# A change to a kernel

A Trainium2 kernel in raw Bass. Each change is traced through the code before it is run; then its result is given, and at the end why.

## The inputs

From the reference program:

~~~python
kernel_name = 'mk_flamingo_gated_d4_seqx_r8_a27d3c'
~~~

The reference program's inputs, by name, type and shape:

~~~text
x: float32 [32, 128, 128]
ctx_1024: float32 [32, 128, 128]
mask_BxSxS2_ff0: float32 [32, 128, 128]
mask_BxS2_ik0: int32 [32, 128]
g_xattn: float32 [4]
g_ffn: float32 [4]
L0_xattn_wq: float32 [128, 128]
L0_xattn_bq: float32 [128]
L0_xattn_wk: float32 [128, 128]
L0_xattn_bk: float32 [128]
L0_xattn_wv: float32 [128, 128]
L0_xattn_bv: float32 [128]
L0_xattn_wo: float32 [128, 128]
L0_xattn_bo: float32 [128]
L0_ffn_w1: float32 [512, 128]
L0_ffn_w2: float32 [128, 512]
L1_ffn_w_gate: float32 [512, 128]
L1_ffn_w_up: float32 [512, 128]
L1_ffn_w_down: float32 [128, 512]
L2_xattn_w_q: float32 [128, 128]
L2_xattn_w_kv: float32 [128, 16]
L2_xattn_w_concat: float32 [128, 128]
L2_ffn_switch_w: float32 [128, 8]
L2_ffn_switch_b: float32 [8]
L2_ffn_w1: float32 [8, 128, 512]
L2_ffn_b1: float32 [8, 512]
L2_ffn_w2: float32 [8, 512, 128]
L2_ffn_b2: float32 [8, 128]
L3_xattn_WQ: float32 [128, 128]
L3_xattn_WK: float32 [128, 128]
L3_xattn_WV: float32 [128, 128]
L3_xattn_WO: float32 [128, 128]
L3_ffn_W_exp: float32 [128, 512]
L3_ffn_b_exp: float32 [512]
L3_ffn_up_weights: float32 [9, 256, 2, 2]
L3_ffn_up_bias: float32 [512]
L3_ffn_down_weights: float32 [9, 256, 2, 2]
L3_ffn_W_con: float32 [512, 128]
L3_ffn_b_con: float32 [128]
L3_ffn_down_bias: float32 [128]
~~~

## The kernel

This version passes the check below. Parts that the changes do not touch are left out, as marked.

~~~python
from contextlib import ExitStack
import concourse.bass as bass
from concourse import mybir
ALU = mybir.AluOpType
ACT = mybir.ActivationFunctionType
AX = mybir.AxisListType
F32 = mybir.dt.float32
BF16 = mybir.dt.bfloat16
F16 = mybir.dt.float16
I32 = mybir.dt.int32
P = 128
NT = 32
NH, DH = 16, 8
NG, HG = 4, 4
NPART = 3
HR = 32
QT = 4
NQ = NT // QT
NP = NT // 2
HID = 512
NC = HID // P
NE = 8
NS = NT + NE
GC = 8
RW = P + 1
REGION = NT * P
ROWS = NE * REGION + NE * P
RING = 8
ROUTE_RING = 16
STAGES = 9
EPS = 1e-5
MAGIC = 1.5 * 2.0 ** 23
HALF_ZERO = 1536.0
TO_HALF = MAGIC + 0x6600
QMAX = 127.0
NEG = -1e9
SCORE_SCALE = DH ** -0.5
L1_SCALE = P ** -0.5
LOOP_FROM = 4
LAST_PHASE = "F3"
ORDER = ["L0", "F0", "L1", "F1", "L2", "F2", "L3", "F3"]
def gated_layers(nc, A, out, q_scratch, v_scratch, o_scratch, slot_in, slot_out):
    phases = ORDER[:ORDER.index(LAST_PHASE) + 1]
    ctx = ExitStack()
    with ctx:
        def sb(name, shape, dt=F32):
            return ctx.enter_context(nc.sbuf_tensor(name, shape, dt))
        def sem(name):
            return ctx.enter_context(nc.semaphore(name))
        bank_pair = [ctx.enter_context(nc.psum_tensor(f"bank{2 * i}{2 * i + 1}", [P, 2, 512], F32)) for i in range(4)]
        bank = [bank_pair[i // 2][:, i % 2, :] for i in range(8)]
        x = sb("x", [P, NT * P])
        context = sb("context", [P, NT * P])
        contextT = sb("contextT", [P, NT * P])
# ... lines 55 to 57 left out
        stats = sb("stats", [P, NT, 6])
        mean = sb("mean", [P, NT])
        rstd = sb("rstd", [P, NT])
        shift = sb("shift", [P, NT])
        var_a = sb("var_a", [P, NT])
        var_b = sb("var_b", [P, NT])
# ... lines 64 to 74 left out
        l0_T = sb("l0_T", [P, 4, P])
# ... lines 76 to 78 left out
        bk_row = sb("bk_row", [P, P])
# ... lines 80 to 124 left out
        q_all = sb("q_all", [P, 2, QT * P])
        k_all = sb("k_all", [P, 2, QT * P])
# ... lines 127 to 137 left out
        VALS = 2 * QT
        VW = 32
# ... lines 140 to 159 left out
        at = ROUTE_RING * RW
# ... lines 161 to 172 left out
                           .rearrange("p (s e) -> p s e", e=NE - 1) for i in range(2))
        hot = sb("hot", [P, 2, QT, NE], BF16)
        starts_0 = sb("starts_0", [P, NE])
        minus_half = sb("minus_half", [P, 2 * QT])
        twice_mean = sb("twice_mean", [P, 2 * QT])
        spread = sb("spread", [P, 2 * QT])
        expert_no = sb("expert_no", [P, NE])
        gate = sb("gate", [P, NT])
        earlier = sb("earlier", [P, P], BF16)
# ... lines 182 to 194 left out
        expert_rows = nc.dram_tensor("expert_rows", (ROWS, RW), F32).ap()
        token_rows = nc.dram_tensor("token_rows", (1 + NT * P + NS * P, P), F32).ap()
# ... lines 197 to 212 left out
        def S(name):
            name = shared_name(name)[0]
            if name not in s:
                s[name] = sem(name)
            return s[name]
        def wait(eng, name, value):
            if not isinstance(value, int) or value > 0:
                eng.wait_ge(S(name), value + shared_name(name)[1])
                if not isinstance(value, int) and eng.engine in (nc.sync.engine, nc.gpsimd.engine):
                    eng.sem_inc(S("sp_passed" if eng.engine == nc.sync.engine else "pool_passed"), 1)
        def up_to(value, most):
            return min(value, most) if isinstance(value, int) else value
        def live(u, n=NT):
            return not isinstance(u, int) or 0 <= u < n
        def each_tile(eng, body, lead=1, tail=1, n=NT, loop_from=LOOP_FROM):
            for t in range(-lead, loop_from):
                body(t, t % 2)
            loop_to = n - max(2, 2 * ((lead + 1) // 2))
            with eng.Fori(loop_from, loop_to - 1, 2) as i:
                body(i, 0)
                body(i + 1, 1)
            for t in range(loop_to, n + tail):
                body(t, t % 2)
        def tile_of(buf, t):
            return buf[:, bass.ds(t * P, P)]
        def column(buf, t):
            return buf[:, bass.ds(t, 1)]
        def over_blocks(ap, n):
            return ap.unsqueeze(1).broadcast_to([ap.shape[0], n, ap.shape[1]])
        ATT = {"L0": dict(number=0, gate=0, lag=4), "L2": dict(number=1, gate=2, lag=2),
               "L3": dict(number=2, gate=3, lag=2)}
        SPLIT_BY_POOL = ("L0", "L3")
        STATS_BEFORE = {"L2": 5, "L3": 7}
        NORMS = {"L2": 4, "L3": 5}
        X_LEAD = 10
        R_XT, R_HOT, R_RANK, R_ROW = 7, 10, 11, 12
        PROJECT = 10
        def iterations(layer):
            return range(-1 - PROJECT if layer == "L0" else -X_LEAD, NT + (R_ROW - QT + 1 if layer == "L2" else ATT[layer]["lag"]))
        def quad_done(t, after):
            return (t - after) // QT if (t - after) % QT == 0 and 0 <= (t - after) // QT < NQ else None
        def quad(t, lead):
            return (t + lead) // QT if (t + lead) % QT == 0 and 0 <= t + lead < NT else None
        def past(eng, name, n):
            if n > 0:
                eng.wait_ge(S(name), n)
        def bit_pairs(layer):
            return NP if layer == "F1" else 0
        def low_halves(ap):
            return ap.bitcast(F16).rearrange("p (f two) -> p two f", two=2)[:, 0, :]
        SET_IDENT, SET_VALS = 5, 9
        block = ctx.enter_context(nc.Block())
        @block.sync
        def _(sp):
            tok = "b s d -> s b d"
            for i, name in enumerate(("L0_xattn_wq", "L0_xattn_wk", "L0_xattn_wv", "L0_xattn_wo")):
                sp.dma_start(l0_nat[:, i, :], A[name]).then_inc(S("w_l0"), 16)
            for c in range(4):
                b = slice(8 * c, 8 * c + 8)
                sp.dma_start(x[:, 1024 * c:1024 * c + 1024].rearrange("p (b d) -> p b d", d=P),
                             A["x"][b].rearrange(tok)).then_inc(S(f"chunk_in{c}"), 16)
                sp.dma_start(context[:, 1024 * c:1024 * c + 1024].rearrange("p (b d) -> p b d", d=P),
                             A["ctx_1024"][b].rearrange(tok)).then_inc(S(f"ctx_in_o_back{c}"), 16)
            def row(name):
                return A[name].unsqueeze(0).broadcast_to([P, A[name].shape[0]])
            def later_weights():
                for n in range(2):
                    sp.wait_ge(S(f"q_out_slot_in{n}"), 16 * NQ // 2)
                sp.dma_start(quant_src[:, 0, :].rearrange("p (c d) -> p c d", d=P),
                             A["L0_ffn_w1"].rearrange("(c p) d -> p c d", p=P)).then_inc(S("w_f0"), 16)
                sp.dma_start(quant_src[:, 2, :], A["L0_ffn_w2"]).then_inc(S("w_f0"), 16)
                sp.dma_start(l2_wq[:, :], A["L2_xattn_w_q"]).then_inc(S("w_att"), 16)
                for i in range(2):
                    sp.dma_start(l2_wkv[:, i, :].rearrange("p (h d) -> p h d", d=DH),
                                 A["L2_xattn_w_kv"][:, i * DH:(i + 1) * DH].unsqueeze(1).broadcast_to([P, NH, DH])
                                 ).then_inc(S("w_att"), 16)
                sp.dma_start(l2_wo[:, :], A["L2_xattn_w_concat"]).then_inc(S("w_att"), 16)
                sp.dma_start(l3_wq[:, :], A["L3_xattn_WQ"]).then_inc(S("w_att"), 16)
                sp.dma_start(l3_wkv[:, 0, :], A["L3_xattn_WK"]).then_inc(S("w_att"), 16)
                sp.dma_start(l3_wkv[:, 1, :], A["L3_xattn_WV"]).then_inc(S("w_att"), 16)
                sp.dma_start(l3_wo[:, :], A["L3_xattn_WO"]).then_inc(S("w_att"), 16)
                sp.dma_start(switch_w[:, :], A["L2_ffn_switch_w"]).then_inc(S("w_moe"), 16)
                sp.dma_start(switch_b[:, :], row("L2_ffn_switch_b")).then_inc(S("w_moe"), 16)
                sp.dma_start(moe_b1n[:, :], A["L2_ffn_b1"].rearrange("e (c p) -> (e c) p", p=P)).then_inc(S("w_moe"), 16)
                sp.dma_start(moe_b2_rows[:, :], A["L2_ffn_b2"].rearrange("e d -> (e d)").unsqueeze(0)
                             .broadcast_to([P, NE * P])).then_inc(S("w_moe"), 16)
                sp.dma_start(con_bias[:, 0, :], row("L3_ffn_b_con")).then_inc(S("w_con"), 16)
                sp.dma_start(con_bias[:, 1, :], row("L3_ffn_down_bias")).then_inc(S("w_con"), 16)
                sp.dma_start(up_row[:, :], A["L3_ffn_up_bias"].unsqueeze(0)).then_inc(S("w_con"), 16)
                sp.dma_start(bf_up[:, 0, 0, :], A["L3_ffn_W_exp"]).then_inc(S("w_f3"), 16)
                sp.dma_start(bf_up[:, 0, 1, :], row("L3_ffn_b_exp")).then_inc(S("w_f3"), 16)
                sp.dma_start(mask_nat[:, :], A["mask_BxS2_ik0"]).then_inc(S("keep_in"), 16)
            def l0_rows():
                for t in iterations("L0"):
# ... lines 307 to 313 left out
                    if live(u):
                        wait(sp, f"L0_oo{u % 2}", 16 * (u // 2 + 1))
                        past(sp, "t_ot", u - 3)
                        sp.dma_start(o_back[:, u % 4, :], o_scratch[u].rearrange("h (r c) d -> (h r) (c d)", r=8)
                                     ).then_inc(S(f"ctx_in_o_back{u % 4}"), 16)
                    c = quad(t, 8)
                    if c is not None:
                        past(sp, "t_xt", c)
                        sp.wait_ge(S(f"q_out_slot_in{c % 2}"), 16 * (c // 2 + 1))
                        sp.dma_start(xn_quad[:, :, :].rearrange("i j (h d) -> i (j h) d", d=DH),
# ... lines 324 to 346 left out
            sp.dma_start(add_mask[:, :].rearrange("p (b d) -> p b d", d=P),
                         A["mask_BxSxS2_ff0"].rearrange(tok)).then_inc(S("mask_in"), 16)
            sp.dma_start(moe_w2[:, :, :, :].rearrange("p e c d -> p (e c) d"),
                         A["L2_ffn_w2"].rearrange("e (c p) d -> p (e c) d", p=P)).then_inc(S("w_exp"), 16)
# ... lines 351 to 391 left out
            def store(t, p):
                u = t - 1
                if live(u):
                    wait(sp, done, u + 1 + before)
                    sp.dma_start(out[bass.ds(u, 1)].rearrange("u s d -> (u s) d"),
                                 tile_of(x, u)).then_inc(S("stored"), 16)
# ... lines 398 to 400 left out
        def _(pool):
            n_set = 0
            def const(ins):
                nonlocal n_set
                n_set += 1
                ins.then_inc(S("pool_set"), 1)
            def settle():
                pool.wait_ge(S("pool_set"), n_set)
# ... lines 409 to 423 left out
            assert n_set == SET_VALS
            pool.memset(minus_half[:, :], -0.5).then_inc(S("pool_link"), 1)
            pool.memset(zeros[:, :], 0.0).then_inc(S("zero_set"), 1)
            pool.iota(slot_no[:, :], [[1, NS]], base=0, channel_multiplier=0,
# ... lines 428 to 434 left out
            pool.iota(starts_0[:, :], [[REGION, NE]], base=0, channel_multiplier=0,
                      allow_small_or_imprecise_dtypes=True).then_inc(S("fut"), 1)
            n_link = 1
            def link(ins):
                nonlocal n_link
                n_link += 1
                ins.then_inc(S("pool_link"), 1)
                pool.wait_ge(S("pool_link"), n_link)
            def norm_of(first, n):
                at, mean2, diff2 = slice(first, first + n), twice_mean[:, 0:n], spread[:, 0:n]
                link(pool.tensor_tensor(var_b[:, at], stats[:, at, 1], stats[:, at, 4], ALU.subtract))
                link(pool.tensor_tensor(diff2, var_b[:, at], var_b[:, at], ALU.mult))
                link(pool.tensor_tensor(var_a[:, at], stats[:, at, 2], stats[:, at, 5], ALU.add))
                link(pool.tensor_scalar(var_a[:, at], var_a[:, at], 4.0 / P, 4.0 * EPS, ALU.mult, ALU.add))
                link(pool.tensor_tensor(var_b[:, at], var_a[:, at], diff2, ALU.add))
                link(pool.tensor_tensor(var_a[:, at], var_b[:, at], minus_half[:, 0:n], ALU.pow))
                link(pool.tensor_scalar(rstd[:, at], var_a[:, at], 2.0, 0.0, ALU.mult, ALU.add))
                link(pool.tensor_tensor(mean2, stats[:, at, 1], stats[:, at, 4], ALU.add))
                link(pool.tensor_scalar(mean2, mean2, -1.0, 0.0, ALU.mult, ALU.add))
                link(pool.tensor_tensor(shift[:, at], mean2, var_a[:, at], ALU.mult))
            for c in range(4):
                pool.wait_ge(S("stats"), 2 * QT * (c + 1))
                norm_of(2 * QT * c, 2 * QT)
                pool.sem_inc(S("a_norm"), 1)
            pool.wait_ge(S("bo"), 1)
            pool.wait_ge(S("a_xn"), NQ)
            pool.tensor_tensor(x[:, :].rearrange("p (t d) -> p t d", d=P),
                               x[:, :].rearrange("p (t d) -> p t d", d=P), over_blocks(bo_row[:, :], NT),
                               ALU.add).then_inc(S("x_bo"), 1)
            def butterfly_weights(n):
                src = A["L3_ffn_up_weights"][n] if n < STAGES else A["L3_ffn_down_weights"][2 * STAGES - 1 - n]
                pool.dma_start(bf_w[:, n % 2, :],
                               src.rearrange("k i j -> (k i j)").unsqueeze(0).broadcast_to([P, 1024])
                               ).then_inc(S(f"bf_in{n % 2}"), 16)
            def butterfly_step(k):
# ... lines 470 to 474 left out
                def half(b, h):
                    if up:
                        return bf_up[:, b].rearrange("p m (n two s) -> p two m n s", two=2, s=w_n)[:, h]
                    return bf_dn[:, b].rearrange("p (n two s) -> p two n s", two=2, s=w_n)[:, h]
                def tmp(j):
                    if up:
                        return bf_t[:, j, :].rearrange("p (m n s) -> p m n s", m=2, s=w_n)
                    return bf_t[:, j, 0:HID // 2].rearrange("p (n s) -> p n s", s=w_n)
# ... lines 483 to 489 left out
                else:
                    if i == 4:
                        pool.wait_ge(S("bf_step"), 6 * n + 4)
                    first = 2 * (i - 4)
                    pool.tensor_tensor(half(dst, i - 4), tmp(first), tmp(first + 1), ALU.add).then_inc(S("bf_step"), 1)
                if i == 5 and n + 2 < 2 * STAGES:
                    pool.wait_ge(S("bf_step"), 6 * n + 6)
# ... lines 497 to 526 left out
                def norm_of_quad(c):
                    pool.wait_ge(S("stats"), NT * 5 + QT * (c + 1))
                    norm_of(QT * c, QT)
                    past(pool, f"scattered_{c % 4}", 16 * QT * (c // 4))
                    for w in range(QT * c, QT * c + QT):
                        pool.tensor_scalar(ring[:, w % ROUTE_RING, 0:P], tile_of(x, w), rstd[:, w:w + 1], shift[:, w:w + 1],
                                           ALU.mult, ALU.add).then_inc(S("R_xn"), 1)
                def rows_of_quad(c):
                    pool.wait_ge(S("R_cnt"), c + 1)
                    first = starts_0[:, :] if c == 0 else starts[:, QT, :]
                    link(pool.tensor_copy(starts[:, 0, :], first))
                    for j in range(QT):
                        link(pool.tensor_tensor(starts[:, j + 1, :], starts[:, j, :], ranks[:, c % 2, 1, j, :], ALU.add))
                    link(pool.tensor_tensor(dest[:, c % 2, :, :], ranks[:, c % 2, 0, :, :], starts[:, 0:QT, :], ALU.add))
                    link(pool.tensor_tensor(dest[:, c % 2, :, :], dest[:, c % 2, :, :], hot[:, c % 2, :, :], ALU.mult))
                    pool.sem_inc(S("R_start"), 1)
                def scatter(c):
                    if c == 0:
                        pool.wait_ge(S("zeroed"), 16 * NE)
                    first = c % 4 * QT
                    past(pool, f"scattered_{c % 4}", 16 * QT * (c // 4))
                    link(pool.iota(ring[:, first:first + QT, P:RW], [[P, QT], [1, 1]], base=1 + QT * P * c,
                                   channel_multiplier=1, allow_small_or_imprecise_dtypes=True))
                    pool.wait_ge(S("R_dest"), c + 1)
                    for t in range(QT * c, QT * c + QT):
                        pool.indirect_dma_start(
                            out=expert_rows, out_offset=bass.IndirectOffsetOnAxis(ap=dest_int[:, t:t + 1], axis=0),
                            in_=ring[:, t % ROUTE_RING, :], in_offset=None).then_inc(S(f"scattered_{c % 4}"), 16)
# ... lines 555 to 570 left out
        def _(act):
            def row(name):
                return A[name].unsqueeze(0).broadcast_to([P, A[name].shape[0]])
# ... lines 574 to 577 left out
            act.dma_start(bo_row[:, :], row("L0_xattn_bo")).then_inc(S("bias_in"), 16)
            act.dma_start(bk_row[:, :], row("L0_xattn_bk")).then_inc(S("bias_in"), 16)
            act.wait_ge(S("gates_in"), 32)
            act.activation(tgate[:, :], gates[:, :], ACT.Tanh).then_inc(S("tgate"), 1)
            def root(n):
                act.wait_ge(S("var"), n - 1)
                act.activation(var_a[:, :], var_b[:, :], ACT.Sqrt).then_inc(S("std"), 1)
            def project(c):
                n = c + 1
                if live(n, NQ):
                    act.wait_ge(S("a_norm"), n // 2 + 1)
                    past(act, "a_xt", n - 1)
                    for j in range(QT):
                        u = QT * n + j
                        m = act.activation(xn_ahead[:, n % 2, j, :], tile_of(x, u), ACT.Identity,
                                           bias=shift[:, u:u + 1], scale=rstd[:, u:u + 1])
                    m.then_inc(S("a_xn"), 1)
                if live(c, NQ):
                    act.wait_ge(S("a_xt"), c + 1)
                    past(act, "a_qp", 2 * (c - 1))
                    act.activation(xnT_ahead[:, c % 2, :], bank[c % 2], ACT.Copy).then_inc(S("a_xe"), 1)
            def attention(layer):
                number, own, lag = ATT[layer]["number"], layer != "L0", ATT[layer]["lag"]
                tiles, quads = number * NT, number * NQ
                own_quads = quads - NQ
# ... lines 603 to 606 left out
                def exponentials(u, g):
                    act.wait_ge(S("t_s2"), 2 * (tiles + u) + g + 1)
                    past(act, "t_pv", 2 * (tiles + u - 1) + g + 1)
                    act.activation(probs[:, 2 * g:2 * g + 2, :, :].rearrange("k g i q -> k (g i q)"),
                                   bank_pair[1][:, :, :].rearrange("k g f -> k (g f)"),
                                   ACT.Exp).then_inc(S("t_ex"), 1)
                def one_head_keys(c, i):
                    if i == 0:
                        past(act, "t_s1", 2 * (tiles + QT * (c - 1)))
                        act.wait_ge(S("t_kn"), quads + c + 1)
                    act.activation(k_one[:, c % 2, i, :], k_all[:, c % 2, :], ACT.Copy, scale=one_head[:, i:i + 1]
                                   ).then_inc(S("t_k1"), 1)
                def one_head_queries(c, i):
                    past(act, "t_s2", 2 * (tiles + QT * (c - 1)))
                    act.wait_ge(S("t_qa"), quads + c + 1)
                    act.activation(q_one[:, c % 2, i, :], q_all[:, c % 2, :], ACT.Copy, scale=one_head[:, i:i + 1]
                                   ).then_inc(S("t_q23" if i >= 2 else "t_q01"), 1)
                for t in iterations(layer):
                    c = quad(t, 5)
                    if c is not None:
                        past(act, "t_s1", 2 * (tiles + QT * (c - 1)))
                        act.wait_ge(S("t_qp" if own else "t_xt"), (own_quads if own else 0) + c + 1)
                        act.activation(q_all[:, c % 2, :], bank[5], ACT.Copy, scale=SCORE_SCALE
                                       ).then_inc(S("t_qa"), 1)
                    c = quad(t, 4)
                    if own and c is not None:
                        past(act, "t_s2", 2 * (tiles + QT * (c - 1)))
                        act.wait_ge(S("t_kp"), quads + c + 1)
                        act.activation(k_all[:, c % 2, :], bank[5], ACT.Copy).then_inc(S("t_kn"), 1)
                    c = quad(t, 2)
                    if own and c is not None:
                        act.wait_ge(S("t_vp"), own_quads + c + 1)
                        past(act, "t_pv", 2 * (tiles + QT * (c - 1)))
                        act.activation(vals[:, c % 2 * QT:c % 2 * QT + QT, :, 0:DH].rearrange("k j h d -> k (j h) d"),
                                       bank[5].rearrange("k (f d) -> k f d", d=DH), ACT.Copy).then_inc(S("t_ve"), 1)
                    if quad(t, 4) is not None:
                        one_head_keys(quad(t, 4), 0)
                    if quad(t, 3) is not None:
                        one_head_keys(quad(t, 3), 2)
                    if live(t):
                        exponentials(t, 0)
                    u = t - 1
                    if live(u):
                        act.wait_ge(S("t_pv"), 2 * (tiles + u) + 2)
                        past(act, "t_ut", tiles + u - 1)
                        act.activation(o_heads[:, u % 2, :], bank[4][:, 0:2 * P], ACT.Copy).then_inc(S("t_ue"), 1)
                    u, w = t - lag, t - R_XT
                    if layer == "L2" and live(w):
                        act.wait_ge(S("R_xt"), w + 1)
                    if live(u):
                        act.wait_ge(S("t_ot"), tiles + u + 1)
                        past(act, "t_yp", tiles + u - 1)
                        act.activation(oT[:, u % 2, :], bank[7][:, 0:P], ACT.Copy).then_inc(S("t_oe"), 1)
                    if layer == "L2" and live(w):
                        past(act, "R_lp", w - 1)
                        act.activation(xnT[:, w % 2, :], bank[7][:, 2 * P:3 * P], ACT.Copy).then_inc(S("R_xe"), 1)
                    u = t + X_LEAD
                    if own and live(u):
                        past(act, "t_xt", quads + u // QT)
                        act.activation(xn_quad[:, u % QT, :], x[:, u * P:(u + 1) * P], ACT.Identity,
                                       bias=shift[:, u:u + 1], scale=rstd[:, u:u + 1]).then_inc(S("t_xn"), 1)
                    c = quad(t, 6)
                    if own and c is not None:
                        act.wait_ge(S("t_xt"), quads + c + 1)
                        past(act, "t_qp", own_quads + c)
                        act.activation(xnT_quad[:, :], bank[5], ACT.Copy).then_inc(S("t_xe"), 1)
                    if quad(t, 4) is not None:
                        one_head_keys(quad(t, 4), 1)
                    if quad(t, 3) is not None:
                        one_head_keys(quad(t, 3), 3)
                    if layer in SPLIT_BY_POOL and quad(t, 2) is not None:
                        one_head_queries(quad(t, 2), 0)
# ... lines 679 to 753 left out
            if "F2" in phases:
# ... lines 755 to 758 left out
                for t in range(-2, NS):
                    if live(t + 2, NS):
                        act.wait_ge(S("G_xt"), t + 3)
                        past(act, "G_hp", t + 1)
                        act.activation(xnT[:, t % 2, :], bank[(4, 7)[t % 2]][:, 0:P], ACT.Copy).then_inc(S("G_xe"), 1)
                    if live(t, NS):
                        e = act.value_load(expert_int[0:1, t:t + 1], min_val=0, max_val=NE - 1)
# ... lines 766 to 774 left out
            if "F3" in phases:
                root(7)
                act.wait_ge(S("f3_bias"), 1)
                def f3(t, p):
                    if live(t + 2):
                        wait(act, "F3_xt", t + 3)
                        wait(act, "F3_hp", t + 1)
                        act.activation(xnT[:, p, :], bank[4 + p][:, 0:P], ACT.Copy).then_inc(S("F3_xe"), 1)
                    if live(t + 1):
                        wait(act, "F3_hp", t + 2)
                        wait(act, "F3_yp", t)
                        for c in range(NC):
                            g = act.activation(hid[:, 1 - p, c * P:(c + 1) * P], bank[1 - p][:, c * P:(c + 1) * P],
                                               ACT.Gelu, bias=up_bias[:, c:c + 1])
                        g.then_inc(S("F3_ge"), 1)
                each_tile(act, f3, lead=2)
        @block.tensor
        def _(pe):
# ... lines 793 to 797 left out
            def project(c):
                n = c + 1
                if live(n, NQ):
                    pe.wait_ge(S("a_xn"), n + 1)
                    pe.wait_ge(S(f"ctx_in_o_back{n // 2}"), 16)
                    past(pe, "a_xe", n - 1)
                    past(pe, "a_ctxT", n - 1)
                    for j in range(QT):
                        pe.transpose(bank[n % 2][:, j * P:(j + 1) * P], xn_ahead[:, n % 2, j, :], ident[:, :])
                    for j in range(QT):
                        m = pe.transpose(bank[2 + n % 2][:, j * P:(j + 1) * P], tile_of(context, QT * n + j), ident[:, :])
                    m.then_inc(S("a_xt"), 1)
                if live(c, NQ):
                    pe.wait_ge(S("a_xe"), c + 1)
                    pe.wait_ge(S("a_ctxT"), c + 1)
                    pe.wait_ge(S("wT_out"), 1)
                    past(pe, "a_qv", 2 * c)
                    for j in range(QT):
                        m = pe.matmul(bank[4][:, j * P:(j + 1) * P], xnT_ahead[:, c % 2, j * P:(j + 1) * P],
                                      l0_T[:, 0, :], start=True, stop=True)
                    m.then_inc(S("a_qp"), 1)
                    for j in range(QT):
                        m = pe.matmul(bank[7][:, j * P:(j + 1) * P], tile_of(contextT, QT * c + j),
                                      l0_T[:, 2, :], start=True, stop=True)
                    m.then_inc(S("a_qp"), 1)
            def attention(layer):
                number, own = ATT[layer]["number"], layer != "L0"
                lag, masked = ATT[layer]["lag"], layer == "L3"
                tiles, quads = number * NT, number * NQ
# ... lines 827 to 829 left out
                if own:
                    pe.wait_ge(S("w_att"), 16 * 8)
                    pe.wait_ge(S("stats"), NT * STATS_BEFORE[layer])
                    if masked:
                        pe.wait_ge(S("masks"), 1)
# ... lines 835 to 838 left out
                def group(buf, u, g):
                    at = slice(u % QT * P, u % QT * P + P)
                    rows = slice(HR * g, HR * g + HR)
                    return buf[rows, u // QT % 2, at] if len(buf.shape) == 3 else buf[rows, u // QT % 2, :, at]
                def pair_of_scores(u, g, v, f):
                    if live(u):
                        pe.wait_ge(S("t_q23"), 2 * (quads + u // QT + 1))
                        pe.wait_ge(S("t_q01"), 2 * (quads + u // QT + 1))
                        past(pe, "t_ex", 2 * (tiles + u) + g)
                    if live(v):
                        pe.wait_ge(S("t_k1"), HG * (quads + v // QT + 1))
                        past(pe, "t_mx", 2 * (tiles + v) + (1 - f))
                    if masked:
                        for b in range(HG):
# ... lines 853 to 896 left out
                def done(n):
                    return tiles + max(0, min(n, NT))
                for t in iterations(layer):
                    u, w = t - lag, t - R_XT
                    routed = layer == "L2" and live(w)
                    if not own and t == 0:
                        pe.wait_ge(S("a_qv"), 2 * NQ)
                    pair_of_scores(t, 0, t + 2, 1)
                    if live(t - 1):
# ... lines 906 to 909 left out
                    if live(u):
                        if own:
                            pe.wait_ge(S("t_on"), tiles + u + 1)
                        else:
                            pe.wait_ge(S(f"ctx_in_o_back{u % 4}"), 16 * (u // 4 + 2))
                        past(pe, "t_oe", tiles + u)
                        pe.transpose(bank[7][:, 0:P], o_tok[:, u % 2, :] if own else o_back[:, u % 4, :], ident[:, :]
# ... lines 917 to 937 left out
                            m = pe.transpose(bank[5][:, j * P:(j + 1) * P], xn_quad[:, j, :], ident[:, :])
                        m.then_inc(S("t_xt"), 1)
                    c = quad(t, 5)
                    if c is not None:
                        pe.wait_ge(S("t_qa"), quads + c + 1)
                        if own:
                            pe.matmul(bank[5], wk, contextT[:, QT * P * c:QT * P * (c + 1)],
                                      start=True, stop=True).then_inc(S("t_kp"), 1)
                        else:
                            pe.wait_ge(S("a_ctxT"), c + 1)
                            for j in range(QT):
                                m = pe.matmul(bank[5][:, j * P:(j + 1) * P], tile_of(contextT, QT * c + j), wk,
                                              start=True, stop=True)
                            m.then_inc(S("t_kp"), 1)
                    pair_of_scores(t, 1, t + 2, 0)
                    if live(t):
# ... lines 954 to 1100 left out
                def load_expert(t):
                    if live(t, NS):
                        expert[t] = pe.value_load(expert_int[0:1, t:t + 1], min_val=0, max_val=NE - 1)
# ... lines 1104 to 1171 left out
        def _(dve):
            n_link = 0
            def link(ins):
                nonlocal n_link
                n_link += 1
                ins.then_inc(S("dve_link"), 1)
                dve.wait_ge(S("dve_link"), n_link)
            n_step = 0
            def step(ins):
                nonlocal n_step
                n_step += 1
                ins.then_inc(S("bit_step"), 1)
                return n_step
            def tile_stats(u):
                if isinstance(u, int):
                    dve.bn_stats(stats[:, u, :], x[:, u * P:(u + 1) * P]).then_inc(S("stats"), 1)
                    return
                dve.bn_stats(stats[:, bass.ds(u, 1), :].rearrange("p u s -> p (u s)"), tile_of(x, u)
                             ).then_inc(S("stats"), 1)
            def norm_stats(n, n_stats=None, scale_by_keep=False):
                dve.wait_ge(S("stats"), NT * (n_stats or n))
                link(dve.tensor_tensor(var_a[:, :], stats[:, :, 2], stats[:, :, 5], ALU.add))
                link(dve.tensor_tensor(var_b[:, :], stats[:, :, 1], stats[:, :, 4], ALU.subtract))
# ... lines 1195 to 1209 left out
            def normed(dst, u, name):
                dve.tensor_scalar(dst, tile_of(x, u), column(mean, u), column(rstd, u), ALU.subtract,
                                  ALU.mult).then_inc(S(name), 1)
# ... lines 1213 to 1224 left out
            dve.sem_inc(S("wT_out"), 1)
            def chunk_stats(c):
                dve.wait_ge(S(f"chunk_in{c}"), 16)
                for u in range(2 * QT * c, 2 * QT * (c + 1)):
                    tile_stats(u)
            chunk_stats(0)
            dve.wait_ge(S("bias_in"), 64)
            dve.wait_ge(S("tgate"), 1)
            dve.tensor_scalar(bo_row[:, :], bo_row[:, :], tgate[:, 0:1], None, ALU.mult).then_inc(S("bo"), 1)
            def project(c):
                n = c + 1
                if c in (0, 2, 4):
                    chunk_stats(c // 2 + 1)
                if live(n, NQ):
                    dve.wait_ge(S("a_xt"), n + 1)
                    dve.tensor_copy(contextT[:, QT * P * n:QT * P * (n + 1)], bank[2 + n % 2]).then_inc(S("a_ctxT"), 1)
                if live(c, NQ):
                    for n, (stage, own_bank, bias) in enumerate(((stage_q, bank[4], bq_row), (stage_v, bank[7], bv_row))):
                        dve.wait_ge(S("a_qp"), 2 * c + n + 1)
                        dve.tensor_tensor(stage[:, QT * c:QT * c + QT, :], own_bank.rearrange("p (j d) -> p j d", d=P),
                                          over_blocks(bias[:, :], QT), ALU.add).then_inc(S("a_qv"), 1)
            def attention(layer):
                number, own = ATT[layer]["number"], layer != "L0"
                lag, gate = ATT[layer]["lag"], ATT[layer]["gate"]
                tiles, quads = number * NT, number * NQ
                def maxima(u, g):
                    order = 1 - g
                    dve.wait_ge(S("t_s1"), 2 * (tiles + u) + order + 1)
                    dve.tensor_reduce(nmax[:, u % 2, 0, :].rearrange("q (g i) -> q g i", i=HG)[:, 2 * g:2 * g + 2, :],
                                      bank_pair[0][:, :, :].rearrange("q g (i k) -> q g i k", i=HG), AX.X, ALU.max,
                                      negate=True).then_inc(S("t_mx"), 1)
                def one_head_queries(c, i):
                    if i == 0:
                        past(dve, "t_s2", 2 * (tiles + QT * (c - 1)))
                        dve.wait_ge(S("t_qa"), quads + c + 1)
                    dve.tensor_scalar(q_one[:, c % 2, i, :], q_all[:, c % 2, :], one_head[:, i:i + 1], None, ALU.mult
                                      ).then_inc(S("t_q01"), 1)
                def by_group(ap):
                    return ap.rearrange("q (g i) -> q g i", i=HG)
                for t in iterations(layer):
                    u, v, w = t - lag, t + 2, t - R_XT
                    c = quad(t, 4)
                    if not own and c is not None:
                        past(dve, "t_s2", 2 * (tiles + QT * (c - 1)))
                        dve.wait_ge(S("t_kp"), quads + c + 1)
                        dve.tensor_tensor(k_all[:, c % 2, :].rearrange("p (j d) -> p j d", d=P),
                                          bank[5].rearrange("p (j d) -> p j d", d=P), over_blocks(bk_row[:, :], QT),
                                          ALU.add).then_inc(S("t_kn"), 1)
                    if live(v):
                        if layer in SPLIT_BY_POOL:
# ... lines 1275 to 1289 left out
                    if parts:
# ... lines 1291 to 1297 left out
                        dve.wait_ge(S("t_na"), n_parts + 1)
                        dve.tensor_tensor(by_group(left), by_group(whole), part[0], ALU.subtract).then_inc(S("t_na"), 1)
                    if live(t - 1):
                        sums = bank[6][:, 0:2 * P].rearrange("q (h c) -> q h c", h=NH)
# ... lines 1302 to 1349 left out
            def hot_experts(c):
                own, of_quad = logits[:, c % 2, :, :], off_max[:, QT * c:QT * c + QT, :]
                most = quad_m.unsqueeze(2).broadcast_to([P, QT, NE])
                numbers = over_blocks(expert_no[:, :], QT)
                dve.wait_ge(S("R_lg"), QT * (c + 1))
                link(dve.tensor_reduce(quad_m, own, AX.X, ALU.max))
                link(dve.tensor_tensor(of_quad, own, most, ALU.subtract))
                link(dve.tensor_scalar(route_a, of_quad, 0.0, float(NE), ALU.is_lt, ALU.mult))
                link(dve.tensor_tensor(route_a, route_a, numbers, ALU.add))
                link(dve.tensor_reduce(quad_m, route_a, AX.X, ALU.min))
                past(dve, "R_start", c - 1)
                dve.tensor_tensor(hot[:, c % 2, :, :], numbers, most, ALU.is_equal).then_inc(S("R_hot"), 1)
# ... lines 1362 to 1591 left out
                def f3(t, p):
                    if live(t + 3):
                        wait(dve, "F3_xt", t + 2)
                        normed(xn[:, 1 - p, :], t + 3, "F3_xn")
                    if live(t):
                        dve.tensor_tensor(tile_of(x, t), tile_of(x, t), con_bias[:, 0, :],
                                          ALU.add).then_inc(S("F3_b"), 1)
                        wait(dve, "F3_b", t + 1)
                        wait(dve, "F3_yp", t + 1)
                        dve.scalar_tensor_tensor(out=tile_of(x, t), in0=bank[2 + p][:, 0:P],
                                                 scalar=tgate[:, 7:8], in1=tile_of(x, t), op0=ALU.mult,
                                                 op1=ALU.add).then_inc(S("F3_res"), 1)
                each_tile(dve, f3, lead=3)
def kernel(**inputs):
# ... lines 1606 to 1611 left out
    for name, a in inputs.items():
        a = _np.ascontiguousarray(a)
        arrays[f"in_{name}_dram"] = a
        args[name] = nc.dram_tensor(f"in_{name}_dram", a.shape, _mybir.dt.from_np(a.dtype), kind="ExternalInput").ap()
    out = nc.dram_tensor("out_0_dram", (NT, P, P), F32, kind="ExternalOutput").ap()
    slots = [nc.dram_tensor(f"slot_{n}", (NS * P, P), F32).ap() for n in ("in", "out")]
    scratch = [nc.dram_tensor(f"{n}_scratch", (NT, NH, P, DH), F32).ap() for n in "qvo"]
# ... lines 1619 to 1622 left out
~~~

## The check

Each version is built for the chip and then run in the instruction-level simulator with its race detector on. The run must end, and the outputs must be finite and agree with the reference within bounds. A version can fail by a data race, a semaphore race, a deadlock, NaN or inf, wrong values, a read of memory that it has not written, or a refusal by the build. The simulator fills memory that was never written with NaN and refuses most reads of bytes that still belong to an earlier tile.

## Change 1, to the kernel above

~~~diff
--- before.py
+++ after.py
@@ -173,9 +173,9 @@
                            .rearrange("p (s e) -> p s e", e=NE - 1) for i in range(2))
         hot = sb("hot", [P, 2, QT, NE], BF16)
         starts_0 = sb("starts_0", [P, NE])
-        minus_half = sb("minus_half", [P, 2 * QT])
-        twice_mean = sb("twice_mean", [P, 2 * QT])
-        spread = sb("spread", [P, 2 * QT])
+        minus_half = sb("minus_half", [P, 3 * QT])
+        twice_mean = sb("twice_mean", [P, 3 * QT])
+        spread = sb("spread", [P, 3 * QT])
         expert_no = sb("expert_no", [P, NE])
         gate = sb("gate", [P, NT])
         earlier = sb("earlier", [P, P], BF16)
@@ -246,7 +246,10 @@
         NORMS = {"L2": 4, "L3": 5}
         X_LEAD = 10
         R_XT, R_HOT, R_RANK, R_ROW = 7, 10, 11, 12
-        PROJECT = 10
+        PROJECT = 14
+        CHUNKS = ((0, 1), (1, 3), (3, 5), (5, 8))
+        def chunk_of(quad_no):
+            return [first <= quad_no < last for first, last in CHUNKS].index(True)
         def iterations(layer):
             return range(-1 - PROJECT if layer == "L0" else -X_LEAD, NT + (R_ROW - QT + 1 if layer == "L2" else ATT[layer]["lag"]))
         def quad_done(t, after):
@@ -265,14 +268,22 @@
         @block.sync
         def _(sp):
             tok = "b s d -> s b d"
-            for i, name in enumerate(("L0_xattn_wq", "L0_xattn_wk", "L0_xattn_wv", "L0_xattn_wo")):
+            def layer0_weight(i, name):
                 sp.dma_start(l0_nat[:, i, :], A[name]).then_inc(S("w_l0"), 16)
+            def chunk_load(c):
+                first, last = CHUNKS[c]
+                b, columns = slice(QT * first, QT * last), slice(QT * first * P, QT * last * P)
+                sp.dma_start(x[:, columns].rearrange("p (b d) -> p b d", d=P),
+                             A["x"][b].rearrange(tok)).then_inc(S(f"chunk_in{c}"), 16)
+                if c == 0:
+                    layer0_weight(2, "L0_xattn_wv")
+                    layer0_weight(1, "L0_xattn_wk")
+                    layer0_weight(3, "L0_xattn_wo")
+                sp.dma_start(context[:, columns].rearrange("p (b d) -> p b d", d=P),
+                             A["ctx_1024"][b].rearrange(tok)).then_inc(S(f"ctx_in_o_back{c}"), 16)
+            layer0_weight(0, "L0_xattn_wq")
             for c in range(4):
-                b = slice(8 * c, 8 * c + 8)
-                sp.dma_start(x[:, 1024 * c:1024 * c + 1024].rearrange("p (b d) -> p b d", d=P),
-                             A["x"][b].rearrange(tok)).then_inc(S(f"chunk_in{c}"), 16)
-                sp.dma_start(context[:, 1024 * c:1024 * c + 1024].rearrange("p (b d) -> p b d", d=P),
-                             A["ctx_1024"][b].rearrange(tok)).then_inc(S(f"ctx_in_o_back{c}"), 16)
+                chunk_load(c)
             def row(name):
                 return A[name].unsqueeze(0).broadcast_to([P, A[name].shape[0]])
             def later_weights():
@@ -317,6 +328,10 @@
                         sp.dma_start(o_back[:, u % 4, :], o_scratch[u].rearrange("h (r c) d -> (h r) (c d)", r=8)
                                      ).then_inc(S(f"ctx_in_o_back{u % 4}"), 16)
                     c = quad(t, 8)
+                    if t == 1 - PROJECT:
+                        c = 0
+                    elif c == 0:
+                        c = None
                     if c is not None:
                         past(sp, "t_xt", c)
                         sp.wait_ge(S(f"q_out_slot_in{c % 2}"), 16 * (c // 2 + 1))
@@ -435,26 +450,27 @@
             pool.iota(starts_0[:, :], [[REGION, NE]], base=0, channel_multiplier=0,
                       allow_small_or_imprecise_dtypes=True).then_inc(S("fut"), 1)
             n_link = 1
-            def link(ins):
+            def link(ins, last=True):
                 nonlocal n_link
                 n_link += 1
                 ins.then_inc(S("pool_link"), 1)
-                pool.wait_ge(S("pool_link"), n_link)
+                if last:
+                    pool.wait_ge(S("pool_link"), n_link)
             def norm_of(first, n):
                 at, mean2, diff2 = slice(first, first + n), twice_mean[:, 0:n], spread[:, 0:n]
-                link(pool.tensor_tensor(var_b[:, at], stats[:, at, 1], stats[:, at, 4], ALU.subtract))
-                link(pool.tensor_tensor(diff2, var_b[:, at], var_b[:, at], ALU.mult))
-                link(pool.tensor_tensor(var_a[:, at], stats[:, at, 2], stats[:, at, 5], ALU.add))
-                link(pool.tensor_scalar(var_a[:, at], var_a[:, at], 4.0 / P, 4.0 * EPS, ALU.mult, ALU.add))
+                link(pool.tensor_tensor(var_b[:, at], stats[:, at, 1], stats[:, at, 4], ALU.subtract), False)
+                link(pool.tensor_tensor(var_a[:, at], stats[:, at, 2], stats[:, at, 5], ALU.add), False)
+                link(pool.tensor_tensor(mean2, stats[:, at, 1], stats[:, at, 4], ALU.add))
+                link(pool.tensor_tensor(diff2, var_b[:, at], var_b[:, at], ALU.mult), False)
+                link(pool.tensor_scalar(var_a[:, at], var_a[:, at], 4.0 / P, 4.0 * EPS, ALU.mult, ALU.add), False)
+                link(pool.tensor_scalar(mean2, mean2, -1.0, 0.0, ALU.mult, ALU.add))
                 link(pool.tensor_tensor(var_b[:, at], var_a[:, at], diff2, ALU.add))
                 link(pool.tensor_tensor(var_a[:, at], var_b[:, at], minus_half[:, 0:n], ALU.pow))
-                link(pool.tensor_scalar(rstd[:, at], var_a[:, at], 2.0, 0.0, ALU.mult, ALU.add))
-                link(pool.tensor_tensor(mean2, stats[:, at, 1], stats[:, at, 4], ALU.add))
-                link(pool.tensor_scalar(mean2, mean2, -1.0, 0.0, ALU.mult, ALU.add))
+                link(pool.tensor_scalar(rstd[:, at], var_a[:, at], 2.0, 0.0, ALU.mult, ALU.add), False)
                 link(pool.tensor_tensor(shift[:, at], mean2, var_a[:, at], ALU.mult))
-            for c in range(4):
-                pool.wait_ge(S("stats"), 2 * QT * (c + 1))
-                norm_of(2 * QT * c, 2 * QT)
+            for first, last in CHUNKS:
+                pool.wait_ge(S("stats"), QT * last)
+                norm_of(QT * first, QT * (last - first))
                 pool.sem_inc(S("a_norm"), 1)
             pool.wait_ge(S("bo"), 1)
             pool.wait_ge(S("a_xn"), NQ)
@@ -585,7 +601,7 @@
             def project(c):
                 n = c + 1
                 if live(n, NQ):
-                    act.wait_ge(S("a_norm"), n // 2 + 1)
+                    act.wait_ge(S("a_norm"), chunk_of(n) + 1)
                     past(act, "a_xt", n - 1)
                     for j in range(QT):
                         u = QT * n + j
@@ -596,6 +612,9 @@
                     act.wait_ge(S("a_xt"), c + 1)
                     past(act, "a_qp", 2 * (c - 1))
                     act.activation(xnT_ahead[:, c % 2, :], bank[c % 2], ACT.Copy).then_inc(S("a_xe"), 1)
+                    if c < NQ // 2:
+                        act.activation(contextT[:, QT * P * c:QT * P * (c + 1)], bank[2 + c % 2], ACT.Copy
+                                       ).then_inc(S("a_ctxT"), 1)
             def attention(layer):
                 number, own, lag = ATT[layer]["number"], layer != "L0", ATT[layer]["lag"]
                 tiles, quads = number * NT, number * NQ
@@ -633,15 +652,18 @@
                         past(act, "t_s2", 2 * (tiles + QT * (c - 1)))
                         act.wait_ge(S("t_kp"), quads + c + 1)
                         act.activation(k_all[:, c % 2, :], bank[5], ACT.Copy).then_inc(S("t_kn"), 1)
+                    if not own and t == -6:
+                        for i in range(HG):
+                            one_head_keys(0, i)
                     c = quad(t, 2)
                     if own and c is not None:
                         act.wait_ge(S("t_vp"), own_quads + c + 1)
                         past(act, "t_pv", 2 * (tiles + QT * (c - 1)))
                         act.activation(vals[:, c % 2 * QT:c % 2 * QT + QT, :, 0:DH].rearrange("k j h d -> k (j h) d"),
                                        bank[5].rearrange("k (f d) -> k f d", d=DH), ACT.Copy).then_inc(S("t_ve"), 1)
-                    if quad(t, 4) is not None:
+                    if quad(t, 4) is not None and (own or t > -3):
                         one_head_keys(quad(t, 4), 0)
-                    if quad(t, 3) is not None:
+                    if quad(t, 3) is not None and (own or t > -3):
                         one_head_keys(quad(t, 3), 2)
                     if live(t):
                         exponentials(t, 0)
@@ -670,9 +692,9 @@
                         act.wait_ge(S("t_xt"), quads + c + 1)
                         past(act, "t_qp", own_quads + c)
                         act.activation(xnT_quad[:, :], bank[5], ACT.Copy).then_inc(S("t_xe"), 1)
-                    if quad(t, 4) is not None:
+                    if quad(t, 4) is not None and (own or t > -3):
                         one_head_keys(quad(t, 4), 1)
-                    if quad(t, 3) is not None:
+                    if quad(t, 3) is not None and (own or t > -3):
                         one_head_keys(quad(t, 3), 3)
                     if layer in SPLIT_BY_POOL and quad(t, 2) is not None:
                         one_head_queries(quad(t, 2), 0)
@@ -799,7 +821,7 @@
                 n = c + 1
                 if live(n, NQ):
                     pe.wait_ge(S("a_xn"), n + 1)
-                    pe.wait_ge(S(f"ctx_in_o_back{n // 2}"), 16)
+                    pe.wait_ge(S(f"ctx_in_o_back{chunk_of(n)}"), 16)
                     past(pe, "a_xe", n - 1)
                     past(pe, "a_ctxT", n - 1)
                     for j in range(QT):
@@ -820,6 +842,11 @@
                         m = pe.matmul(bank[7][:, j * P:(j + 1) * P], tile_of(contextT, QT * c + j),
                                       l0_T[:, 2, :], start=True, stop=True)
                     m.then_inc(S("a_qp"), 1)
+                if c == 0:
+                    for j in range(QT):
+                        m = pe.matmul(bank[6][:, j * P:(j + 1) * P], tile_of(contextT, j), l0_T[:, 1, :],
+                                      start=True, stop=True)
+                    m.then_inc(S("t_kp"), 1)
             def attention(layer):
                 number, own = ATT[layer]["number"], layer != "L0"
                 lag, masked = ATT[layer]["lag"], layer == "L3"
@@ -846,6 +873,7 @@
                         pe.wait_ge(S("t_q01"), 2 * (quads + u // QT + 1))
                         past(pe, "t_ex", 2 * (tiles + u) + g)
                     if live(v):
+                        pe.wait_ge(S("t_qa"), quads + v // QT + 1)
                         pe.wait_ge(S("t_k1"), HG * (quads + v // QT + 1))
                         past(pe, "t_mx", 2 * (tiles + v) + (1 - f))
                     if masked:
@@ -938,7 +966,7 @@
                             m = pe.transpose(bank[5][:, j * P:(j + 1) * P], xn_quad[:, j, :], ident[:, :])
                         m.then_inc(S("t_xt"), 1)
                     c = quad(t, 5)
-                    if c is not None:
+                    if c is not None and (own or c > 0):
                         pe.wait_ge(S("t_qa"), quads + c + 1)
                         if own:
                             pe.matmul(bank[5], wk, contextT[:, QT * P * c:QT * P * (c + 1)],
@@ -1225,24 +1253,33 @@
             dve.sem_inc(S("wT_out"), 1)
             def chunk_stats(c):
                 dve.wait_ge(S(f"chunk_in{c}"), 16)
-                for u in range(2 * QT * c, 2 * QT * (c + 1)):
+                for u in range(QT * CHUNKS[c][0], QT * CHUNKS[c][1]):
                     tile_stats(u)
             chunk_stats(0)
             dve.wait_ge(S("bias_in"), 64)
             dve.wait_ge(S("tgate"), 1)
             dve.tensor_scalar(bo_row[:, :], bo_row[:, :], tgate[:, 0:1], None, ALU.mult).then_inc(S("bo"), 1)
             def project(c):
-                n = c + 1
-                if c in (0, 2, 4):
-                    chunk_stats(c // 2 + 1)
-                if live(n, NQ):
-                    dve.wait_ge(S("a_xt"), n + 1)
-                    dve.tensor_copy(contextT[:, QT * P * n:QT * P * (n + 1)], bank[2 + n % 2]).then_inc(S("a_ctxT"), 1)
+                if c == -1:
+                    chunk_stats(1)
                 if live(c, NQ):
+                    if c >= NQ // 2:
+                        dve.wait_ge(S("a_xt"), c + 1)
+                        dve.wait_ge(S("a_ctxT"), c)
+                        dve.tensor_copy(contextT[:, QT * P * c:QT * P * (c + 1)], bank[2 + c % 2]
+                                        ).then_inc(S("a_ctxT"), 1)
                     for n, (stage, own_bank, bias) in enumerate(((stage_q, bank[4], bq_row), (stage_v, bank[7], bv_row))):
                         dve.wait_ge(S("a_qp"), 2 * c + n + 1)
                         dve.tensor_tensor(stage[:, QT * c:QT * c + QT, :], own_bank.rearrange("p (j d) -> p j d", d=P),
                                           over_blocks(bias[:, :], QT), ALU.add).then_inc(S("a_qv"), 1)
+                if c == 0:
+                    dve.wait_ge(S("t_kp"), 1)
+                    dve.tensor_tensor(k_all[:, 0, :].rearrange("p (j d) -> p j d", d=P),
+                                      bank[6].rearrange("p (j d) -> p j d", d=P), over_blocks(bk_row[:, :], QT),
+                                      ALU.add).then_inc(S("t_kn"), 1)
+                    chunk_stats(2)
+                if c == 2:
+                    chunk_stats(3)
             def attention(layer):
                 number, own = ATT[layer]["number"], layer != "L0"
                 lag, gate = ATT[layer]["lag"], ATT[layer]["gate"]
@@ -1264,7 +1301,7 @@
                 for t in iterations(layer):
                     u, v, w = t - lag, t + 2, t - R_XT
                     c = quad(t, 4)
-                    if not own and c is not None:
+                    if not own and c is not None and c > 0:
                         past(dve, "t_s2", 2 * (tiles + QT * (c - 1)))
                         dve.wait_ge(S("t_kp"), quads + c + 1)
                         dve.tensor_tensor(k_all[:, c % 2, :].rearrange("p (j d) -> p j d", d=P),
~~~

### Trace

1. Hunks in order.
- `minus_half`, `twice_mean`, `spread` widen from 8 to 12 columns.
- `PROJECT` 10 to 14; `CHUNKS` and `chunk_of` added.
- sp loads chunks of 1, 2, 2, 3 quads, with the layer 0 weights reordered.
- sp loads quad 0 of `xn_quad` at t = -13.
- Pool `link` may skip its wait; `norm_of` is reordered.
- ACT and PE wait by `chunk_of`; ACT copies `contextT` quads 0..3 from banks 2/3; key heads of quad 0 move to t = -6.
- PE makes quad 0 keys in bank 6 and increments `t_kp`; `pair_of_scores` gains a `t_qa` wait; the c = 0 key matmul leaves quad(t, 5).
- DVE: new `chunk_stats`, `contextT` copies for c >= 4, `k_all[:, 0]` inside `project(0)`.

2. Chunks. Columns are 0..511, 512..1535, 1536..2559 and 2560..4095; batches are 0..3, 4..11, 12..19 and 20..31. The union is 32 tiles, each once. `chunk_of` gives 0,1,1,2,2,3,3,3 for quads 0..7. Pool waits for `stats` at 4, 12, 20 and 32, and DVE issues statistics in exactly that order. ACT for quad 3 waits `a_norm` >= 3, whose norm covers tiles 12..19. `ctx_in_o_back{c}` still receives one 16 each, so the later base `16 * (u // 4 + 2)` holds.

3. Weights. `w_l0` still reaches 64. Its waits are in left-out lines; only a full count is sound for several DMAs in flight, and destinations `l0_nat[:, i, :]` keep their indices.

4. Could dropped Pool waits expose stale data? The Trainium skill's GPSIMD page says that consecutive Pool instructions are no barrier between cores and that a semaphore wait is what orders them. First group: `var_b`, `var_a`, `mean2` are written from `stats`, with no mutual operand; the third waits for all three increments, since `n_link` counts them. Second group: `diff2` from `var_b`, `var_a` in place, `mean2` in place, disjoint; the wait again covers three. Then `var_b` and the power each wait. `rstd` (unwaited) and `shift` only read `var_a`, and the last wait counts both before `sem_inc(S("a_norm"), 1)`. Slices reach n = 12 in the final chunk, which is the new width, and the memset covers `minus_half[:, :]`. Arithmetic is unchanged.

5. Is there a cycle in the projection? PE `project(-1)` transposes quad 0 after `a_xn` 1. DVE does `chunk_stats(1)` there. PE `project(0)` needs `a_xn` 2, so `a_norm` 2, so `stats` 12: available. ACT then copies bank 0 and bank 2 (`a_xe` 1, `a_ctxT` 1); PE makes `a_qp` 1 and 2, then `t_kp` 1. DVE consumes these and runs `chunk_stats(2)`. PE `project(2)` needs quad 3, `a_norm` 3, which comes after DVE `project(0)`. Quad 5 needs `a_norm` 4, after DVE `project(2)`, which needs only `a_qp` 6 from PE `project(2)`. No edge points backward.

6. Can `a_ctxT` be met by the wrong engine? ACT increments to 4 for c = 0..3. DVE at c = 4 waits for `a_xt` 5 and `a_ctxT` 4 before its own copy, so 5 is always DVE's. PE `project(4)` waits for 5 before the V matmul reads `contextT`. At n = 5 PE waits 4, so quad 3's copy out of bank 3 is finished before bank 3 is rewritten. At c = 7, 8 is waited and every bank 2/3 reader is done before scores use `bank_pair[1]`. The ACT copy from PSUM writes fp32 to SBUF, which is legal.

7. Bank 6. PE has waited `a_ctxT` 1 and `wT_out` before reading `contextT` tiles 0..3 and `l0_T[:, 1, :]`, the `wk` index. Four 128-column outputs fill one 2 KiB bank, each a single start/stop group, so cleared bits lose no sum. DVE waits `t_kp` 1 and had waited `bias_in` 64 for `bk_row`. Might a later PE write hit bank 6 while DVE reads? Those attention products follow scores waiting `t_k1` >= 4, whose ACT producer waited `t_kn` 1. That chain orders the reuse for anything issued after the first scores.

8. Key counts. ACT at t = -6 increments `t_k1` four times. quad(t, 4) = 0 at t = -4 and quad(t, 3) = 0 at t = -3 both fail `t > -3`; quad 1 comes at t = 0 and 1 and is kept. Last, c = 7 comes at t = 24 and 25. Total 32, four per quad. `t_kp` and `t_kn`: one early plus c = 1..7, giving 8. `k_all[:, 0]` is rewritten at c = 2 only after `t_s2` 8.

9. Does early `t_k1` release a score before `q_all` exists? Formerly ACT's queue put `t_qa` first. The new `pe.wait_ge(S("t_qa"), quads + v // QT + 1)` asks for 1 at v = 0, 2 at v = 4 and 8 at v = 31. ACT issues these at t = -5, -1 and 23, ahead of PE's need at -2, 2 and 29. Owned layers already had them implied.

10. Bank 5 loses PE's `t_qa` wait for c = 0. Could quad 1's transpose overwrite bank 5 while ACT still reads quad 0? The call site and its waits are left out. `pair_of_scores(t, 0, t + 2, 1)` at t = -2 is issued first in that iteration and waits `t_qa` 1, so a transpose with lead 6 is closed by it. A lead of 7, guarded only by `t_kn`, would be open. ACT's `quad(t, 6)` consumer fits either lead. This stays the one exposed spot, though PE iterations at t >= -2 are safe.

11. Early q load. At t = -13 sp waits `q_out_slot_in0` >= 16. The issue of the quad 0 store is left out; with `project` driven by t + `PROJECT`, quad 0 belongs to t = -14, and `1 - PROJECT` agrees with that. Quad 0 at t = -8 becomes None, so it loads once; quad 1 at t = -4 still waits `t_xt` 1. `xn_quad` has no earlier tenant visible. `q_scratch` reading follows the full 16.

12. Start of iterations: L0 begins at -15, projection 7 falls at -7 (assuming the same driver), before keys at -6 and q at -5. PE's `a_qv` 16 wait at t = 0 still guards banks 4 and 7.

13. Weighing. Count changes balance and the split-engine semaphore `a_ctxT` is ordered. The riskiest new access is the bank 5 reuse after quad 0, closed by the new `t_qa` wait if the transpose is issued at t = -2. The early q load is second; a store issued later than its wait would hang sp. Neither is shown faulty by the printed lines. The forecast is a pass.

Verdict before the run: it passes the check (chance of passing: 80 in 100).

### Result

The version passed the check. It also gave the right result on a Trainium2 chip.

## Why change 1 passed

A near version failed with a data race:

~~~text
RaceCondition: Single-core race (core 0)
WRITE(q_all) without proper synchronization with prior op READ(q_all) which is PE instruction #141, but this WRITE is only synchronized with PE instructions through #140.
Prior Instruction I-7109 :  PE Matmult wait:S[t_k1]>=4 out=[dt.float32@bank01_set:[[1024, 128], [1, 512]]] in=[dt.float32@k_one_set+262144:[[4096, 32], [512, 4], [1, 128]], dt.float32@q_all_set+65536:[[1024, 32], [1, 128]]] start_tensor_calc=True stop_tensor_calc=True tile_size=(32, 128) tile_position=(64, 0) 
[cut]
~~~

From that version to this one:

~~~diff
--- before.py
+++ after.py
@@ -874,4 +874,5 @@
                         past(pe, "t_ex", 2 * (tiles + u) + g)
                     if live(v):
+                        pe.wait_ge(S("t_qa"), quads + v // QT + 1)
                         pe.wait_ge(S("t_k1"), HG * (quads + v // QT + 1))
                         past(pe, "t_mx", 2 * (tiles + v) + (1 - f))
~~~

The weakest place is the first layer 0 score product on quad 0. The change lets ACT build all four `k_one` heads at `t == -6`, one iteration before it writes `q_all[:, 0]` at t = -5. In the kernel before, those heads came at t = -4 and -3, after that write in ACT's program, so `t_k1` >= 4 also implied `t_qa` >= 1. Moved earlier, it implies only that the keys exist.

The near version lacks one line, `pe.wait_ge(S("t_qa"), quads + v // QT + 1)`. Its message names a PE Matmult with `wait:S[t_k1]>=4` that reads `k_one_set+262144` and `q_all_set+65536`. Both offsets are partition 64, with 4096 and 1024 elements per partition, and `q_all` slot 0. The simulator met that read first and then a WRITE to `q_all` ordered only with PE through #140. The printed code fits ACT's quad 0 copy, though the message gives no id for the write.

The added wait asks for `t_qa` 1 at v = 0, so the product starts after the copy. It asks for 2 at v = 4, issued by ACT at t = -1 ahead of PE's t = 2. The deciding rule comes from the code: a semaphore wait covers only what precedes its increments. The message confirms the pair's reader.

The trace in hindsight. The forecast was right. Step 9 decided it: it asked whether early `t_k1` frees a score before `q_all` exists, and closed that with the new `t_qa` wait, the exact line the near version lacks. Step 13 ranked bank 5 reuse as riskiest and `q_all` not at all, yet the near run failed on `q_all`; the same wait serves both if the transpose has lead 6. Steps 10, 11 and 12 rested on left-out lines: the transpose call site, the quad 0 store and the loop driving `project`; step 3 rested on the unseen `w_l0` wait. The pass shows no race or hang at those places in this version, but does not print their leads. A transpose with lead 7 is not run.

To carry over. When a producer's increments are moved earlier in its engine's program, list every other write or read that the old wait implied through program order, and check that each consumer still waits for it, by name or through another wait that implies it, as `q_all` needed `t_qa` beside `t_k1`.
